# A change to a kernel

A Trainium2 kernel in raw Bass. Each change is traced through the code before it is run; then its result is given, and at the end why.

## The inputs

From the reference program:

~~~python
kernel_name = 'mk_adaln_ffn_d4_seqx_r8_c55d27'
~~~

The reference program's inputs, by name, type and shape:

~~~text
x: float32 [64, 32, 512]
itok_B_3_7: int32 [64]
itok_B_2_6: int32 [64]
itok_Bx16_0_63: int32 [64, 16]
itok_B_207_1644: int32 [64]
itok_B_0_30: int32 [64]
L0_cond_weight: float32 [8, 512, 512]
L0_ffn_gate_w: float32 [512, 8]
L0_ffn_up_w: float32 [512, 1024]
L0_ffn_down_w: float32 [1024, 512]
L0_ffn_fc1_w: float32 [512, 256]
L0_ffn_fc2_w: float32 [256, 512]
L0_ffn_expert_w: float32 [256, 256]
L0_ffn_ln_gamma: float32 [512]
L0_ffn_ln_beta: float32 [512]
L1_cond_W_gate: float32 [1376, 512]
L1_cond_W_up: float32 [1376, 512]
L1_cond_W_down: float32 [512, 1376]
L1_cond_A_gate: float32 [1, 16, 16, 512]
L1_cond_B_gate: float32 [1, 16, 1376, 16]
L1_cond_A_up: float32 [1, 16, 16, 512]
L1_cond_B_up: float32 [1, 16, 1376, 16]
L1_cond_A_down: float32 [1, 16, 16, 1376]
L1_cond_B_down: float32 [1, 16, 512, 16]
L1_ffn_W_base: float32 [512, 512]
L1_ffn_b_base: float32 [512]
L1_ffn_W_gate: float32 [8, 512]
L1_ffn_W_thr: float32 [1, 512]
L1_ffn_b_thr: float32 [1]
L1_ffn_A: float32 [8, 16, 512]
L1_ffn_B: float32 [8, 512, 16]
L2_cond_Wq: float32 [4096, 512]
L2_cond_Wk: float32 [1024, 512]
L2_cond_Wv: float32 [1024, 512]
L2_cond_Wo: float32 [512, 4096]
L2_cond_q_norm_w: float32 [128]
L2_cond_k_norm_w: float32 [128]
L2_cond_k_cache: float32 [64, 32, 8, 128]
L2_cond_v_cache: float32 [64, 32, 8, 128]
L2_ffn_W_base: float32 [512, 512]
L2_ffn_b_base: float32 [512]
L2_ffn_W_router: float32 [8, 512]
L2_ffn_A: float32 [8, 16, 512]
L2_ffn_B: float32 [8, 512, 16]
L3_cond_weights: float32 [32, 32, 32]
L3_ffn_W: float32 [512, 512]
L3_ffn_bias: float32 [512]
L3_ffn_A: float32 [16, 16, 512]
L3_ffn_Bf: float32 [16, 512, 16]
L3_ffn_coeffs: float32 [16]
L3_ffn_scales: float32 [16]
~~~

## The kernel

This version passes the check below. Parts that the changes do not touch are left out, as marked.

~~~python
from contextlib import ExitStack
import itertools
import numpy as np
import concourse.bass as bass
from concourse import mybir
F32 = mybir.dt.float32
F32R = mybir.dt.float32r
I32 = mybir.dt.int32
U32 = mybir.dt.uint32
ALU = mybir.AluOpType
ACT = mybir.ActivationFunctionType
AX = mybir.AxisListType.X
P = 128
NT = 16
NB = 64
# ... lines 16 to 19 left out
class Stage:
# ... lines 21 to 24 left out
    def sb(self, name, shape, dt=F32):
        return self.mem.enter_context(self.nc.sbuf_tensor(f"{self.name}_{name}", shape, dt))
    def ps(self, name, shape):
        return self.mem.enter_context(self.nc.psum_tensor(f"{self.name}_{name}", shape, F32))
    def pair(self, name, shape):
        return self.sb(name + "H", shape, F32R), self.sb(name + "L", shape, F32R)
    def sem(self, name):
        s = self.marks.enter_context(self.nc.semaphore(f"{self.name}_{name}"))
        self.sems.append(s)
        return s
    def slots(self, name, n, shape, dt=F32, each=1, sems=None, bufs=None):
        return Slots(self, name, n, shape, dt, each, sems, bufs)
    def const(self, name, shape, dt=F32):
        return self.sb(name, shape, dt), self.sem(name)
# ... lines 39 to 41 left out
class Slots:
    def __init__(self, st, name, n, shape, dt, each, sems, bufs):
        self.n, self.each = n, each
        self.bufs = bufs or [st.sb(f"{name}{i}", shape, dt) for i in range(n)]
        self.sems = sems or [st.sem(f"{name}{i}") for i in range(n)]
    def __getitem__(self, k):
        return self.bufs[k % self.n]
    def sem(self, k):
        return self.sems[k % self.n]
    def at(self, k, part=None):
        return 16 * (self.each * (k // self.n) + (part or self.each))
    def landed(self, k, part=None):
        return self.sem(k), self.at(k, part)
class Chain:
    def __init__(self, sem):
        self.sem, self.n = sem, 0
# ... lines 58 to 62 left out
class Weights:
    def __init__(self, st, n, cols, tiles, name="stage", pooled=True, own=0, bufs=None, sems=None):
        self.tiles, self.pooled, self.own = tiles, pooled, own
        self.raw = st.slots(name, n, [P, cols], bufs=bufs, sems=sems)
# ... lines 67 to 97 left out
class Front:
    def __init__(self, st, src, ident, ahead, dst, banks, sems=None, name="front", first=0, bufs=None):
        self.src, self.ident, self.dst, self.first = src, ident, dst, first
        self.nat = st.slots(name + "_nat", ahead, [P, D], sems=sems, bufs=bufs)
# ... lines 102 to 139 left out
def low_part(e, pair, src):
    return e.tensor_tensor(pair[1], src, pair[0].bitcast(F32), ALU.subtract)
# ... lines 142 to 147 left out
def l0_cond(nc, A, S):
    st = Stage(nc, "l0c")
    NG = NB // 4 + 7
    NL = 4 * NG
# ... lines 152 to 156 left out
    y = st.slots("y", 2, None, bufs=S["quarters"][0:2])
    idr, idr_in = st.const("idr", [NB, NB], I32)
    idc, idc_in = st.const("idc", [NB, 1], I32)
    iota, iota_in = room[0:NB, 9, 0:NL], st.sem("iota")
    icol, icol_in = st.const("icol", [NB, 1])
    row = room[0:NB, 8, 0:NL]
    val = st.sb("val", [NB, 8])
    m4, m4_in = room[0:NB, 10, :], st.sem("m4")
    m16, m16_in = st.const("m16", [NB, NT])
    pcol, pcol_in = st.const("pcol", [P, 1])
# ... lines 167 to 179 left out
    with nc.Block() as block:
        @block.sync
        def _(sp):
            sp.dma_start(idr[:, :], A["ids0"].rearrange("(a n) -> a n", a=1).broadcast_to([NB, NB])).then_inc(idr_in, 16)
            sp.dma_start(idc[:, :], A["ids0"].rearrange("(n a) -> n a", a=1)).then_inc(idc_in, 16)
            sp.dma_start(iota[:, :], A["iota544"][0:NB, 0:NL]).then_inc(iota_in, 16)
# ... lines 186 to 228 left out
        def _(dve):
# ... lines 230 to 250 left out
            for z in (idr_in, idc_in, iota_in, icol_in):
# ... lines 252 to 255 left out
            dve.scalar_tensor_tensor(row[:, 0:NB], row[:, 0:NB], 64.0, iota[:, 0:NB], ALU.mult, ALU.add).then_inc(*steps.mark())
# ... lines 257 to 264 left out
            dve.tensor_scalar(row[:, :], iota[:, :], val[:, 5:6], None, ALU.is_equal).then_inc(placed, 1)
# ... lines 266 to 326 left out
class Lead:
    def __init__(self, S, mem):
        def tile(name, shape, dt=F32R):
            return mem.enter_context(S["nc"].sbuf_tensor("lead_" + name, shape, dt))
# ... lines 331 to 338 left out
        self.banks = [mem.enter_context(S["nc"].psum_tensor(f"bank{i}", [P, D], F32)) for i in range(8)]
# ... lines 340 to 354 left out
def l0_ffn(nc, A, S, before):
    st = Stage(nc, "l0f")
# ... lines 357 to 369 left out
    gam, gam_in = st.const("gam", [P, D])
    bet, bet_in = st.const("bet", [P, D])
    def part(pair, name, k0, kn):
        return *sl(pair, S_, slice(k0, k0 + kn), S_), rows_of(A[name], k0, kn)
    w = Weights(st, 3, 1024, [part(up, "up", k, 1) for k in range(4)] +
                [part(ex, "exT", 0, 2), part(fc2, "fc2", 0, 2), part(fc1, "fc1", 0, 4),
                 (gw[:, :, 0:8], gw[:, :, 8:16], rows_of(A["gw"], 0, 4))] +
                [part(down, "down", 2 * k, 2) for k in range(4)], bufs=lead.ring)
# ... lines 378 to 381 left out
    w2 = Weights(st, 2, D, [(*lead.base[f][m], A[n][f].rearrange("p (k n) -> p k n", k=4))
                            for f in (2, 3, 0, 1) for m, n in enumerate(("wgT", "wuT"))] +
                 [(lead.aw[:, 8 * m:8 * m + 4, h], lead.aw[:, 8 * m + 4:8 * m + 8, h], rows_of(A[n], 0, 4)[:, :, h])
                  for m, n in enumerate(("agT", "auT")) for h in halves], name="stage2", pooled=False, bufs=front.nat.bufs[2:4])
    tokens = Front(st, S["x1"], ident, 2, lambda t: sl(fc1, S_, S_, slice(t * P, (t + 1) * P)), lead.banks[6:8],
                   name="tokens", bufs=front.nat.bufs[0:2])
# ... lines 388 to 391 left out
    subj, subj_in = st.const("subj", [1, NB], I32)
# ... lines 393 to 395 left out
        st.sem(n) for n in ("fc_mm", "lat_hi", "lat_lo", "gate_mm", "rows_set", "row_copied", "row_turned", "logit", "top", "pair_sum"))
# ... lines 397 to 425 left out
    with nc.Block() as block:
# ... lines 427 to 566 left out
        def _(dve):
# ... lines 568 to 581 left out
            for cb in range(4):
                for m in range(8):
# ... lines 584 to 588 left out
                    low_part(dve, sl(hT, S_, m, S_), r).then_inc(h_lo, 1)
                    if cb == 0:
# ... lines 591 to 593 left out
                        if m >= 6:
                            z = m - 6
                            dve.wait_ge(ex_hi, z + 1)
                            low_part(dve, sl(exf, S_, z, S_), front.ps[z][:, :, :].rearrange("p a n -> p (a n)")).then_inc(ex_lo, 1)
                    if cb == 3 and m < 4:
                        w2.low(dve, m)
                for m in range(2):
                    dve.wait_ge(lat_hi, 2 * cb + m + 1)
                    low_part(dve, sl(lat, S_, m, S_), bank(cb, 8 + m)[:, :]).then_inc(lat_lo, 1)
# ... lines 603 to 715 left out
def l1_up(nc, A, S, before):
    st = Stage(nc, "l1u")
# ... lines 718 to 723 left out
    raw = st.slots("raw", 2, None, each=16, sems=S["rows_in"], bufs=[lead.rows, st.sb("rows1", [P, 2, FT * P])])
# ... lines 725 to 732 left out
    w = Weights(st, 5, None, [(*base_tile(m, f), A[n][f].rearrange("p (k n) -> p k n", k=4))
                           for f in range(4, FT) for m, n in enumerate(("wgT", "wuT"))],
                pooled=False, bufs=S["quarters"] + [st.sb("stage4", [P, D])])
    def base_at(f):
        return 2 * f - 8
    front = Front(st, S["x1"], ident, 2, lambda t: sl(xT[t // 2 % 2], S_, S_, slice(t % 2 * P, (t % 2 + 1) * P)),
                  lead.banks[6:8], first=2, bufs=lead.nat)
    stacked, t_mm, masked, t_hi, t_lo = (st.sem(n) for n in ("stacked", "t_mm", "masked", "t_hi", "t_lo"))
# ... lines 741 to 760 left out
    def bank_free(pe, *key):
        u = use[key] - 6
        if u in (-3, -2, -1):
            pe.wait_ge(*{-3: (masked, 2), -2: (gated, 2), -1: (made, 2)}[u])
        if u >= 0:
            kind, c, i = used[u]
            if kind == "t":
                pe.wait_ge(masked, 2 * c + i + 1)
# ... lines 769 to 772 left out
    with nc.Block() as block:
# ... lines 774 to 811 left out
        def _(act):
# ... lines 813 to 817 left out
            def lora(c):
                for m in range(2):
                    act.wait_ge(masked, 2 * c + m + 1)
# ... lines 821 to 848 left out
        def _(dve):
# ... lines 850 to 859 left out
            def lora(c):
                for m in range(2):
# ... lines 862 to 865 left out
                    dve.tensor_tensor(tmp[m][:, :], bank("t", c, m), bm[:, :], ALU.mult).then_inc(masked, 1)
                    dve.wait_ge(t_hi, i + 1)
                    low_part(dve, sl(tp[c % 2], S_, m, S_), tmp[m][:, :]).then_inc(t_lo, 1)
            def stack(n):
                if n < len(steps):
# ... lines 871 to 873 left out
                    low_part(dve, sl(bs, S_, S_, fc), raw[c][:, :, fc]).then_inc(bs_lo, 1)
# ... lines 875 to 933 left out
def l1_down(nc, A, S, before):
    st = Stage(nc, "l1d")
    C = 256
    ids, ids_in = st.const("ids", [1, NB], I32)
# ... lines 938 to 942 left out
    bm, bm_in = st.const("bm", [P, C])
    pw = [st.ps(f"pw{i}", [P, D]) for i in range(8)]
    tmp = [st.sb(f"tmp{i}", [P, C]) for i in range(2)]
    raw = st.slots("r", 4, None, bufs=S["quarters"][2:4] + [st.sb(f"r{i}", [P, D]) for i in (2, 3)], sems=S["act_in"])
# ... lines 947 to 953 left out
    w = Weights(st, 4, None, [t for z in zip(base_tiles, lora_tiles) for t in z] +
                [(*sl(ahead.gates, S_, slice(k, k + 2), S_), rows_of(A[ahead.src], k, 2)) for k in (0, 2)], pooled=False,
                bufs=S["quarters"][0:2] + [st.sb(f"stage{i}", [P, D]) for i in (2, 3)], sems=S["wd_in"])
    a_hi, a_lo, a_used = (st.sem(n) for n in ("a_hi", "a_lo", "a_used"))
    stacked, t_mm, masked, t_hi, t_lo = (st.sem(n) for n in ("stacked", "t_mm", "masked", "t_hi", "t_lo"))
# ... lines 959 to 963 left out
    def bank_free(pe, cb, i):
        u = 6 * cb + i - 8
        if u >= 0:
# ... lines 967 to 969 left out
            else:
                pe.wait_ge(masked, 2 * cb + i - 3)
    with nc.Block() as block:
# ... lines 973 to 1041 left out
        def _(act):
# ... lines 1043 to 1057 left out
            def inner(cb):
                for q in range(2):
                    act.wait_ge(masked, 2 * cb + q + 1)
# ... lines 1061 to 1090 left out
        def _(dve):
            r = [dve.alloc_register(f"dvedn{m}") for m in range(8)]
            def low(cb, ks):
                for k in ks:
                    i = FT * cb + k
                    dve.wait_ge(a_hi, i + 1)
                    low_part(dve, sl(ap[i % NA], S_, S_), raw[i][:, :]).then_inc(a_lo, 1)
# ... lines 1098 to 1111 left out
            for cb in range(4):
                stack(2 * cb)
                stack(2 * cb + 1)
                for c in (2 * cb, 2 * cb + 1):
                    dve.wait_ge(b_hi, c + 1)
                    low_part(dve, sl(bd[c % 2], S_, S_), br[c][:, :]).then_inc(b_lo, 1)
# ... lines 1118 to 1124 left out
                else:
                    for t in range(3):
                        i = 4 * FT + t
                        dve.wait_ge(a_hi, i + 1)
                        low_part(dve, ahead.dT[t], raw[i][:, :].rearrange("p (k n) -> p k n", k=4)).then_inc(a_lo, 1)
# ... lines 1130 to 1134 left out
                for q in range(2):
# ... lines 1136 to 1138 left out
                    dve.tensor_tensor(tmp[q][:, :], bank(cb, 4 + q)[:, 0:C], bm[:, :], ALU.mult).then_inc(masked, 1)
                for q in range(2):
                    dve.wait_ge(t_hi, 2 * cb + q + 1)
                    low_part(dve, sl(td, S_, cs[q]), tmp[q][:, :]).then_inc(t_lo, 1)
        @block.tensor
        def _(pe):
# ... lines 1145 to 1152 left out
            def outer(cb):
# ... lines 1154 to 1160 left out
            for cb in range(4):
# ... lines 1162 to 1167 left out
                else:
                    for n in range(4):
# ... lines 1170 to 1174 left out
                        if n == 0:
                            outer(cb - 1)
# ... lines 1177 to 1183 left out
            outer(3)
# ... lines 1185 to 1194 left out
class Rope:
    def __init__(self, st, A, S):
        self.A, self.out = A, S["tabs"]
        self.posi, self.posi_in = st.const("posi", [P, NT], I32)
        self.pcol, self.pcol_in = st.const("pcol", [P, 1])
        self.invf, self.invf_in = st.const("invf", [P, 64])
        self.ws = [st.const(f"w{n}", [P, P]) for n in "qk"]
# ... lines 1202 to 1263 left out
class Tables:
    def __init__(self, st, A, S):
        self.A, self.x, self.ident = A, S["x2"], S["ident"][0]
# ... lines 1267 to 1279 left out
    def late(self, sp, tt, stores):
# ... lines 1281 to 1287 left out
    def on_vector(self, dve, tt, banks):
        if 13 <= tt < 15:
            t = tt - 13
            dve.wait_ge(self.hi, t + 1)
            low_part(dve, self.xT[t], banks[t][:, :].rearrange("p (k n) -> p k n", k=4)).then_inc(self.lo, 1)
# ... lines 1293 to 1315 left out
class Blocks:
    def __init__(self, st, A, S, w):
        self.A, self.w = A, w
        self.bd = S["bd"]
        self.wg, self.wg_in = S["wg"]
        self.jm, self.jm_in = st.const("jm", [P, 4])
        self.masked, self.hi, self.lo = st.sem("wx_masked"), st.sem("bd_hi"), st.sem("bd_lo")
    def wx(self, m):
        return self.w.raw.bufs[m // 2][:, 512 * (m % 2):512 * (m % 2) + 512].rearrange("p (t j d) -> p t j d", t=4, j=4)
    def fetch(self, sp):
        sp.dma_start(self.jm[:, :], self.A["jmask"]).then_inc(self.jm_in, 16)
    def mask(self, dve, m):
# ... lines 1328 to 1331 left out
        for j in range(4):
            dve.tensor_scalar(self.wx(m)[:, :, j, :], self.wg[:, 4 * m:4 * m + 4, :], self.jm[:, j:j + 1], None,
                              ALU.mult).then_inc(self.masked, 1)
    def high(self, act, m):
        act.wait_ge(self.masked, 4 * m + 4)
        act.activation(self.bd[0][:, 4 * m:4 * m + 4, :, :], self.wx(m), ACT.Copy).then_inc(self.hi, 1)
    def low(self, dve, m):
        dve.wait_ge(self.hi, m + 1)
        low_part(dve, sl(self.bd, S_, slice(4 * m, 4 * m + 4), S_, S_), self.wx(m)).then_inc(self.lo, 1)
# ... lines 1341 to 1348 left out
class Fold:
    def __init__(self, st, A, S):
        self.A, self.src = A, S["x3"]
        self.base, self.xn, self.xh, self.sides, self.mixed = S["base3"], S["xn"], S["xh"], S["sides"], S["mixed"]
        self.whole, self.whole_in = st.const("whole", [P, 4, D])
        self.araw, self.a_in = st.const("araw", [P, 2, D])
        self.braw, self.b_in = st.const("braw", [P, 2, D])
        self.a3, self.b3 = st.pair("a3", [P, 2, D]), st.pair("b3", [P, 2, D])
        self.cf, self.cf_in = st.const("cf", [P, 2])
        self.sc, self.sc_in = st.const("sc", [P, 2])
        self.cw, self.cw_set = st.const("cw", [P, 2])
# ... lines 1360 to 1363 left out
        A = self.A
# ... lines 1365 to 1368 left out
    def late(self, sp, tt, stores):
# ... lines 1370 to 1395 left out
    def on_vector(self, dve, tt, banks):
# ... lines 1397 to 1400 left out
        if tt == 4:
            dve.wait_ge(self.a_hi, 1)
            low_part(dve, sl(self.a3, S_, S_, S_), self.araw[:, :, :]).then_inc(self.a_lo, 1)
        if tt == 6:
            dve.wait_ge(self.b_hi, 1)
            low_part(dve, sl(self.b3, S_, S_, S_), self.braw[:, :, :]).then_inc(self.b_lo, 1)
        if 9 <= tt < 12:
            t = tt - 9
            dve.wait_ge(self.x_hi, t + 1)
            low_part(dve, sl(self.xh[t], S_, S_), self.xn[t][:, :]).then_inc(self.x_lo, 1)
# ... lines 1411 to 1416 left out
        if 12 <= tt < 16:
            k = tt - 12
            dve.wait_ge(self.base_hi, k + 1)
            low_part(dve, sl(self.base, S_, k, S_), self.whole[:, k, :]).then_inc(self.base_lo, 1)
# ... lines 1421 to 1434 left out
def moe(nc, A, S, before, kind, Beside):
    st = Stage(nc, f"moe{kind}")
# ... lines 1437 to 1461 left out
    w = Weights(st, 5, None, [(*sl(base, S_, slice(k, k + 1), S_), rows_of(A[f"base{kind}"], k, 1)) for k in range(4)] +
                [(*sl(bt, S_, S_, S_), A[f"bt{kind}"].unsqueeze(1))], pooled=False,
                bufs=S["quarters"] + [st.sb("stage4", [P, D])], sems=S["base_in"][kind])
    bias, bias_in = st.const("bias", [P, D])
    if kind == 1:
        bthr, bthr_in = st.const("bthr", [P, 1])
        hthr, halved = st.const("hthr", [P, 1])
        tanhed, widened = st.sem("tanhed"), st.sem("widened")
    else:
        iota, iota_in = st.const("iota", [P, 8])
# ... lines 1472 to 1475 left out
    with nc.Block() as block:
        @block.sync
        def _(sp):
# ... lines 1479 to 1495 left out
            else:
                sp.dma_start(iota[:, :], A["iota8"]).then_inc(iota_in, 16)
# ... lines 1498 to 1505 left out
            for tt in range(NT):
# ... lines 1507 to 1510 left out
                beside.late(sp, tt, xr)
# ... lines 1512 to 1566 left out
        def _(dve):
            steps = Chain(step)
            def parts(tt):
                if tt < NT:
                    dve.wait_ge(d_hi, tt - 2)
                    low_part(dve, sl(dT[tt % 8], S_, S_, S_), dr[tt - 3][:, :, :]).then_inc(d_lo, 1)
# ... lines 1573 to 1588 left out
            def top2_gates(tt, s, lg):
# ... lines 1590 to 1597 left out
                if tt == 0:
                    dve.wait_ge(iota_in, 16)
                dve.tensor_scalar(s[:, 40:48], iota[:, :], s[:, 24:25], None, ALU.is_equal).then_inc(*steps.mark())
                dve.wait_ge(*steps.last())
                dve.scalar_tensor_tensor(s[:, 48:56], iota[:, :], s[:, 25:26], s[:, 40:48], ALU.is_equal, ALU.add).then_inc(*steps.mark())
# ... lines 1603 to 1622 left out
            def lora(tt):
                if tt < NT:
                    dve.wait_ge(h_hi, tt + 1)
                    low_part(dve, sl(hT[tt % 4], S_, S_), pt[tt % 2][:, 0:P]).then_inc(h_lo, 1)
# ... lines 1627 to 1697 left out
def l2_qkv(nc, A, S, before):
    st = Stage(nc, "l2q")
    ident, _ = S["ident"]
    K0, (q0, q0_in), (kn0, kn0_in) = S["keys"], S["q0"], S["kn0"]
    xT = token_parts(S)
    wq = [(K0[:, 0:12, :, :].rearrange("p a z n -> p (a z n)").rearrange("p (k n) -> p k n", k=4),
           S["head"][:, :].rearrange("p (k n) -> p k n", k=4)), st.pair("w1", [P, 4, 768])]
    w = Weights(st, 3, None, [(*sl(wq[hg % 2], S_, slice(k, k + 1), S_), rows_of(A["wqkv"][hg], k, 1)) for hg in range(8) for k in range(4)],
                own=4, bufs=S["wq_raw"], sems=S["wq_in"])
    tab, tab_in = st.const("tab", [1, 16], I32)
# ... lines 1708 to 1727 left out
    st0, st0_in = S["stage"]
# ... lines 1729 to 1731 left out
    def key_part(i, z):
        if i < 4:
            return K0[:, 4 * i:4 * i + 4, z, :]
# ... lines 1735 to 1747 left out
    with nc.Block() as block:
        @block.sync
        def _(sp):
# ... lines 1751 to 1764 left out
            def page(j):
# ... lines 1766 to 1768 left out
                sp.dma_start(st0[:, j:j + 1, :], A["kT"][0, bass.ds(v, 1)].rearrange("a p n -> p a n")).then_inc(st0_in[j // 4], 16)
            def cache_pages(i):
                sp.wait_ge(part_lo, i - 3)
                sp.dma_start(st0[:, 4 * (i % 4):4 * (i % 4) + 4, :],
                             A["kT"][0, 4 * (i - 4):4 * (i - 3)].rearrange("a p n -> p a n")).then_inc(st0_in[i % 4], 16)
            r = [sp.alloc_register(f"sppage{m}") for m in range(8)]
            w.fetch(sp, 3)
            for k in range(10, 16):
                sp.wait_ge(*before_x.landed(k))
            x_tile(2)
            x_tile(3)
            sp.dma_start(tab[:, :], A["table"].rearrange("(a n) -> a n", a=1)[:, 0:16]).then_inc(tab_in, 16)
            for n, (hg, tt) in enumerate(steps):
                if n == 5 * NT:
                    sp.wait_ge(tab_in, 16)
                if n == 4 * NT + 8:
                    sp.dma_start(seqi[:, :], row_bc(A["seq"], NB)).then_inc(seqi_in, 16)
                    sp.dma_start(tabx[:, :], A["tabx"]).then_inc(tabx_in, 16)
                    sp.dma_start(pr[:, :], A["p8"]).then_inc(pr_in, 16)
                if hg == 5:
                    page(tt)
                if hg == 7 and tt >= 1:
                    cache_pages(tt + 3)
                if n == 7 * NT + 1:
                    sp.wait_ge(qkv_mm, 7 * NT)
                    sp.wait_ge(*qo.landed(3 * NT))
# ... lines 1795 to 1800 stand in the diff
                    w.fetch(sp, 4 * hg + 4 + begin[tt])
                sp.wait_ge(v_copied, n + 1)
                sp.dma_start(S["vn"][tt * P:(tt + 1) * P, hg * P:(hg + 1) * P], vs[n][:, :]).then_inc(vs.sem(n), 16)
                if n >= 2:
                    stores(n - 2)
                if n == 4 * NT:
                    before.clear(sp)
            cache_pages(19)
            stores(N - 2)
            stores(N - 1)
        @block.gpsimd
        def _(pool):
            for k in range(10, 16):
                pool.wait_ge(*before_x.landed(k))
            pool.memset(half[:, :], -0.5).then_inc(half_set, 1)
            pool.wait_ge(half_set, 1)
            for j in (1, 3):
                pool.wait_ge(tabs_in[j], 32)
            lo, hi = slice(0, 64), slice(64, P)
            for n, (hg, tt) in enumerate(steps):
                k = 4 * hg + 4 + finish.get(tt, -1)
                if hg < 7 and tt in finish and w.by_pool(k):
                    w.low(pool, k)
                q, r, f = qs[n % 2], rot[n % 2], r5[n % 3]
                pool.wait_ge(q_copied, n + 1)
                if n >= 2:
# ... lines 1827 to 1834 left out
        def _(act):
# ... lines 1836 to 1859 left out
            def keys(i):
# ... lines 1861 to 1865 left out
                act.activation(key_part(i, 0), st0[:, 4 * (i % 4):4 * (i % 4) + 4, :], ACT.Copy).then_inc(part_hi, 1)
# ... lines 1867 to 1898 left out
        def _(dve):
            def tokens(t):
                if t < NT:
                    dve.wait_ge(x_hi, t - 1)
                    low_part(dve, xT[t], bank("x", t)[:, 0:4, :]).then_inc(x_lo, 1)
            def turned_parts(n):
                ps = bank("q", n)
                dve.wait_ge(o_hi, 2 * n + 1)
                low_part(dve, [qo[n][:, :, z, :].rearrange("p b (h s) -> p h b s", h=4) for z in range(2)],
                         ps[:, 0:4, :].rearrange("p h (b s) -> p h b s", b=4)).then_inc(o_lo, 1)
                dve.wait_ge(o_hi, 2 * n + 2)
                low_part(dve, [ko[n][:, z, :] for z in range(2)], ps[:, 4, :]).then_inc(o_lo, 1)
            def keys(i):
                dve.wait_ge(part_hi, i + 1)
                low_part(dve, [key_part(i, z) for z in range(2)], st0[:, 4 * (i % 4):4 * (i % 4) + 4, :]).then_inc(part_lo, 1)
            for k in range(4):
                w.low(dve, k)
            for j in (0, 2):
                dve.wait_ge(tabs_in[j], 32)
            for n, (hg, tt) in enumerate(steps):
                q, r, f, s, o = qs[n % 2], rot[n % 2], r5[n % 3], sq[n % 2], qn[n % 3]
                if hg == 0:
                    tokens(tt + 2)
                k = 4 * hg + 4 + finish.get(tt, 0)
                if hg < 7 and tt in finish and not w.by_pool(k):
                    w.low(dve, k)
                dve.wait_ge(squared, n + 1)
                if n >= 3:
                    dve.wait_ge(scaled, 5 * (n - 2))
                dve.reduce_sum(f[:, 0:5], s[:, :, :], AX).then_inc(summed, 1)
                dve.wait_ge(summed, n + 1)
                dve.tensor_scalar(f[:, 5:10], f[:, 0:5], 1.0 / 128, 1e-6, ALU.mult, ALU.add).then_inc(varied, 1)
                if n >= 3:
                    dve.wait_ge(turned, n - 2)
                dve.tensor_tensor(o[:, 0:4, :].rearrange("p h (z d) -> p h z d", z=2), q[:, 0:4, :].rearrange("p h (z d) -> p h z d", z=2),
                                  cos_q[:, :, tt, :].unsqueeze(1).broadcast_to([P, 4, 2, 64]), ALU.mult).then_inc(cosed, 1)
                dve.tensor_tensor(o[:, 4, :].rearrange("p (z d) -> p z d", z=2), q[:, 4, :].rearrange("p (z d) -> p z d", z=2),
                                  cos_k[:, :, tt, :], ALU.mult).then_inc(cosed, 1)
                dve.wait_ge(cosed, 2 * n + 2)
                dve.wait_ge(turned_by, 4 * n + 4)
                dve.tensor_tensor(o[:, :, :], o[:, :, :], r[:, :, :], ALU.add).then_inc(joined, 1)
                if n >= 2:
# ... lines 1941 to 1946 stand in the diff
                if n in (5 * NT + 1, 5 * NT + 2):
                    h = n - 5 * NT - 1
                    dve.wait_ge(tabx_in, 16)
                    dve.wait_ge(pr_in, 16)
                    dve.tensor_scalar(rows[:, h, :], tabx[:, :], 8.0, pr[:, h:h + 1], ALU.mult, ALU.add).then_inc(looked, 1)
            turned_parts(N - 2)
            keys(16)
            turned_parts(N - 1)
            keys(17)
        @block.tensor
        def _(pe):
            def bank_free(*key):
                u = use[key] - 2
                if u >= 0:
                    kind, i = used[u]
                    if kind == "x":
                        pe.wait_ge(x_lo, i - 1)
                    else:
                        pe.wait_ge(o_lo, 2 * i + 2)
            def tokens(t):
                if t < NT:
                    pe.wait_ge(*nat.landed(t - 2))
                    bank_free("x", t)
                    for k in range(4):
                        i = pe.transpose(bank("x", t)[:, k, :], nat[t][:, k * P:(k + 1) * P], ident[:, :])
# ... lines 1972 to 1992 left out
                if tt == 0:
                    w.ready_to(pe, 4 * hg + 3)
                if n >= 2:
                    pe.wait_ge(v_copied, n - 1)
                for cols in columns:
                    i = part(n, range(4) if n else (3,), cols)
                i.then_inc(qkv_mm, 1)
                if n >= 2:
                    turn(n - 2)
            turn(N - 2)
            turn(N - 1)
    st.mem.close()
    before.marks.close()
    S["qkv_stores"] = qo, ko, vs
    return st
def l2_attn(nc, A, S, before):
    st = Stage(nc, "l2a")
    quads = st.slots("quads", 2, [P, 4, 256], each=2)
    combos = st.slots("combos", 1, [P, 4, 256])
    KV = 17 * 32
    G = 2 * NB
    U = G * 4
    LT, LV = 5, 6
    ident, _ = S["ident"]
    st0, st0_in = S["stage"]
# ... lines 2018 to 2024 stand in the diff
    Qr = st.slots("Q", 2, None, bufs=[q0, st.sb("Q1", [P, 4, 2, P], F32R)], sems=[q0_in, st.sem("Q1")])
    kr = st.slots("kn", 1, None, bufs=[kn0], sems=[kn0_in])
    Nr = st.slots("vn", 2, [P, 4, P], each=4)
    Br = [st.sb(f"B{i}", [P, KV]) for i in range(2)]
    ps_s = [st.ps(f"s{i}", [P, 1024]) for i in range(2)]
    ps_t = [st.ps(f"t{i}", [P, 4, P]) for i in range(2)]
    ps_x = [st.ps(f"x{i}", [P, D]) for i in range(2)]
    smr = [st.sb(f"sm{i}", [P, KV]) for i in range(2)]
    prr = [st.sb(f"p{i}", [P, KV]) for i in range(6)]
    pNr = [st.sb(f"pnew{i}", [P, P]) for i in range(3)]
    ptr = [st.sb(f"pt{i}", [P, 4, P]) for i in range(2)]
# ... lines 2036 to 2042 stand in the diff
    turned, new_turned, t_copied, new_copied, pv_mm, o_copied = (
        st.sem(n) for n in ("turned", "new_turned", "t_copied", "new_copied", "pv_mm", "o_copied"))
    change = {4 * (NB - 2) + 2: 4, 4 * (NB - 2) + 3: 5, 4 * (NB - 1): 6, 4 * (NB - 1) + 2: 7}
    def by_pool(n):
        return n == 5
    def chunk_done(e, n):
        if by_pool(n):
            e.wait_ge(chunk_g, 1)
        else:
            e.wait_ge(chunk_v, {3: 1, 4: 2, 6: 3, 7: 4}[n])
    def copied_v(g):
        return 4 * g + (6 if g >= NB else 0)
    def copied_g(g):
        return 12 * g - (6 if g >= NB else 0)
    def page_copies(e, r, g, js, mark):
        half, b = divmod(g, NB)
        K = Kr[g % 2]
        if g >= 2:
            e.wait_ge(score_mm, 4 * (g - 1))
        e.reg_load(r[0:len(js)], tab[0:1, b * 16 + js[0]:b * 16 + js[0] + len(js)])
        for m, j in enumerate(js):
            v = e.snap(r[m], min_val=0, max_val=63)
            e.tensor_copy(K[:, j:j + 1, :, :].rearrange("p a z n -> p a (z n)"),
                          Kall[:, bass.ds(v, 1), :, :].rearrange("p a z n -> p a (z n)")).then_inc(mark, 1)
    def chunk_tiles(n):
        half, m = divmod(n, 4)
        return [Kall[:, 16 * m:16 * m + 16, z, :] for z in range(2)]
    late = slice(8, 16)
# ... lines 2071 to 2089 left out
                i - LT if 0 <= i - LT < U else None, i - LV if 0 <= i - LV < U else None)
    with nc.Block() as block:
        @block.sync
        def _(sp):
            def start_chunk(n):
                half, m = divmod(n, 4)
                buf, sem = stage[n % 3]
                if n >= 6:
                    chunk_done(sp, n - 3)
                sp.dma_start(buf[:, :, :], A["kT"][half, 16 * m:16 * m + 16].rearrange("a p n -> p a n")).then_inc(sem, 16)
            def fetch(g):
                half, b = divmod(g, NB)
                if b % 4 == 0:
                    if g:
                        sp.wait_ge(keyed, g)
                    sp.dma_start(kn0.rearrange("p h z x -> p h (z x)").bitcast(F32), S["kn"][half, b // 4]).then_inc(kr.sem(g // 4), 16)
                if g >= 2:
                    sp.wait_ge(score_mm, 4 * (g - 1))
                sp.dma_start(Qr[g][:, :, :, :].rearrange("p h z x -> p h (z x)").bitcast(F32), S["qT"][half, b]).then_inc(Qr.sem(g), 16)
            def fetch_new_values(g):
                half, b = divmod(g, NB)
                if g >= 2:
                    sp.wait_ge(pv_mm, 4 * (g - 1))
                else:
                    sp.wait_ge(cleared, g + 1)
# ... lines 2115 to 2121 stand in the diff
                    sp.wait_ge(*r.landed(k))
            for i in range(U + LV):
                sc, nm, tr, pv = units(i)
                if pv is not None and pv % 8 == 7:
                    k = pv // 8
                    sp.wait_ge(o_copied, pv + 1)
                    sp.dma_start(pair_at(k)[:, 0:2, :], quads[k][:, 0:2, :]).then_inc(quads.sem(k), 16)
                    sp.dma_start(pair_at(k)[:, 2, :], quads[k][:, 3, :]).then_inc(quads.sem(k), 16)
                if pv is not None and pv % 8 == 2 and pv >= 8:
                    store_combos(sp, pv // 8 - 1)
                if sc is not None:
                    g, hg = divmod(sc, 4)
                    if hg == 1:
                        fetch_new_values(g)
                    if hg == 0 and g + 1 < G:
                        fetch(g + 1)
                    if sc in (4, 8, 12):
                        start_chunk(sc // 4 + 3)
                    if change.get(sc) == 4:
                        start_chunk(7)
                    if sc == U // 2:
                        before.clear(sp)
                    if sc == U - 40:
                        chunk_done(sp, 6)
                        sp.dma_start(st0[:, :, :].rearrange("p (k a) n -> p k (a n)", k=8),
                                     A["wo4"][0:8, :, 3, :].rearrange("k p n -> p k n")).then_inc(S["wo_in"], 16)
                    if sc == U - 2:
                        sp.wait_ge(pages_v, copied_v(G - 1))
                        sp.wait_ge(pages_g, copied_g(G - 1))
                        for q, last in enumerate((NB // 4, 3 * NB // 4)):
                            for k in (last - 2, last - 1):
                                sp.wait_ge(*quads.landed(k))
                            S["parts"].fetch(sp, q)
        @block.gpsimd
        def _(pool):
            r = [pool.alloc_register(f"poolpage{m}") for m in range(12)]
# ... lines 2158 to 2165 stand in the diff
                    pool.wait_ge(pv_mm, 4 * (g - 1))
# ... lines 2167 to 2172 stand in the diff
                g, hg = divmod(sc, 4)
                if hg == 1 and g:
                    values(g)
                if hg == 2 and g % 2 and g >= 3:
                    combine(pool, (g - 3) // 2)
                n = g + 1
                if n < G and n != NB and hg == 0:
                    page_copies(pool, r, n, range(4, 16), pages_g)
                if change.get(sc) == 5:
                    low(5)
                if change.get(sc) == 7:
                    for m in range(4, 8):
                        chunk_done(pool, m)
                    page_copies(pool, r, n, range(10, 16), pages_g)
        @block.scalar
        def _(act):
            def high(n):
                buf, sem = stage[n % 3]
                act.wait_ge(sem, 32 if n == 7 else 16)
                act.wait_ge(pages_v, copied_v(NB - 1))
                act.wait_ge(pages_g, copied_g(NB - 1))
                act.activation(chunk_tiles(n)[0], buf[:, :, :], ACT.Copy).then_inc(chunk_hi, 1)
            for z in st0_in:
                act.wait_ge(z, 128)
            act.activation(chunk_tiles(3)[0][:, late, :], st0[:, late, :], ACT.Copy).then_inc(chunk_hi, 1)
# ... lines 2198 to 2215 left out
                    act.wait_ge(maxed, sc + 1)
                    if sc >= 6:
                        act.wait_ge(turned, sc - 5)
                    act.activation(prr[sc % 6][:, :].rearrange("p (k g j) -> p g k j", k=4, j=8),
                                   smr[sc % 2][:, :].rearrange("p (g k j) -> p g k j", k=4, j=8), ACT.Exp, bias=s[:, 1:2], scale=-1.0,
                                   accum_out=s[:, 2:3]).then_inc(exped, 1)
                    if sc in change:
                        high(change[sc])
        @block.vector
        def _(dve):
            r = [dve.alloc_register(f"dvepage{m}") for m in range(8)]
            def low(n):
                dve.wait_ge(chunk_hi, n - 2)
                low_part(dve, chunk_tiles(n), stage[n % 3][0][:, :, :]).then_inc(chunk_v, 1)
            def new_keys(g):
                half, b = divmod(g, NB)
                dve.wait_ge(*kr.landed(g // 4))
                if g >= 2:
                    dve.wait_ge(score_mm, 4 * (g - 1))
                dve.tensor_copy(Kr[g % 2][:, 16, :, :].rearrange("p z (h s) -> p h z s", h=4),
                                kn0[:, :, :, 32 * (b % 4):32 * (b % 4) + 32]).then_inc(keyed, 1)
            def mask(g):
                half, b = divmod(g, NB)
                if g:
                    new_keys(g)
# ... lines 2241 to 2249 stand in the diff
                sc, nm, tr, pv = units(i)
                if sc is not None:
                    g, hg = divmod(sc, 4)
                    s = str_[sc % 4]
                    dve.wait_ge(score_mm, sc + 1)
                    dve.wait_ge(masked, g + 1)
                    if sc >= 2:
                        dve.wait_ge(exped, sc - 1)
                    if sc >= 4:
                        dve.wait_ge(newed, sc - 3)
# ... lines 2260 to 2265 stand in the diff
                    g, hg = divmod(nm, 4)
                    s, p = str_[nm % 4], prr[nm % 6]
                    dve.wait_ge(exped, nm + 1)
                    dve.reciprocal(s[:, 3:4], s[:, 2:3]).then_inc(inverted, 1)
                    dve.wait_ge(inverted, nm + 1)
                    p4 = p[:, :].rearrange("p (k n) -> p k n", k=4)
                    dve.tensor_scalar(p4[:, :, 0:P], p4[:, :, 0:P], s[:, 3:4], None, ALU.mult).then_inc(scaled, 1)
                    if hg == 0 and g >= 3:
                        dve.wait_ge(new_turned, g - 2)
                    dve.tensor_scalar(pNr[g % 3][:, 32 * hg:32 * hg + 32].rearrange("p (k j) -> p k j", k=4), p4[:, :, P:136],
                                      s[:, 3:4], None, ALU.mult).then_inc(newed, 1)
                if tr is not None and tr % 4 == 0:
                    g = tr // 4
                    dve.wait_ge(new_turned, g + 1)
                    if g >= 2:
                        dve.wait_ge(pv_mm, 4 * (g - 1))
                    dve.tensor_copy(pnr[g % 2][:, :], ps_x[tr % 2][:, 0:P]).then_inc(new_copied, 1)
                if sc is not None:
                    g, hg = divmod(sc, 4)
                    n = g + 1
                    if n < G and n != NB:
                        if hg < 2:
                            page_copies(dve, r, n, (range(2), range(2, 4))[hg], pages_v)
                        if hg == 2:
                            mask(n)
                    if sc in change and not by_pool(change[sc]):
                        low(change[sc])
                    if change.get(sc) == 7:
                        for m in range(4, 8):
                            chunk_done(dve, m)
                        page_copies(dve, r, n, range(5), pages_v)
                        page_copies(dve, r, n, range(5, 10), pages_v)
                        mask(n)
        @block.tensor
        def _(pe):
            for i in range(U + LV):
                sc, nm, tr, pv = units(i)
                if sc is not None:
# ... lines 2304 to 2310 left out
                    if hg == 0:
                        pe.wait_ge(*Qr.landed(g))
                        pe.wait_ge(pages_v, copied_v(g))
                        pe.wait_ge(pages_g, copied_g(g))
                        pe.wait_ge(keyed, g + 1)
# ... lines 2316 to 2334 left out
                if pv is not None:
                    g, hg = divmod(pv, 4)
                    V, vn, pt, px = Vr[g], Nr[g], ptr[pv % 2], ps_x[pv % 2]
# ... lines 2338 to 2340 left out
                    if hg == 0:
                        pe.wait_ge(*Vr.landed(g))
                        pe.wait_ge(*Nr.landed(g))
# ... lines 2344 to 2352 left out
class Parts:
    def __init__(self, S, sems):
        self.ao, self.sems = S["ao"], sems
        self.bufs = [S["nc"].alloc_sbuf_tensor_at(f"part{i}", [P, 4096], F32, offset=S["cache_at"] + 16384 * i)[:, :] for i in range(4)]
# ... lines 2357 to 2361 left out
    def fetch(self, sp, q):
        p, h, n = self.keys[q]
        c = (1, 0, 5, 3, 4, 2, 6)[p]
        sp.dma_start(self.bufs[q % 4].rearrange("p (k x) -> p k x", k=8),
                     self.ao[h, 8 * n:8 * n + 8, :, c].rearrange("k p j x -> p k (j x)")).then_inc(self.sems[q % 4], 16)
    def landed(self, q):
        return self.sems[q % 4], 16 * (q // 4 + 1)
    def tile(self, q, head):
        return self.bufs[q % 4].rearrange("p (b h s) -> p b h s", b=16, h=8)[:, :, head, :]
# ... lines 2371 to 2373 left out
    def landed(self, i):
        cb, m = divmod(i, 4)
        return self.sems[m // 2][cb // 2], 16
def l2_out(nc, A, S, before):
    st = Stage(nc, "l2o")
# ... lines 2379 to 2381 left out
    st0 = S["stage"][0]
    w = Weights(st, 2, None, [(*ahead.gates, rows_of(A[ahead.src], 0, 4))], pooled=False,
                bufs=[st0[:, 8 * i:8 * i + 8, :].rearrange("p a n -> p (a n)") for i in range(2)])
    blocks = Blocks(st, A, S, w)
    head = nc.alloc_sbuf_tensor_at("wr_head", [P, 3072], F32, offset=S["head_at"])
    early = st0[:, :, :].rearrange("p (k a) n -> p k (a n)", k=8)
# ... lines 2388 to 2397 left out
        st.sem(n) for n in ("x_copied", "y_copied", "x_added", "y_added", "joined", "finished"))
# ... lines 2399 to 2451 left out
    with nc.Block() as block:
# ... lines 2453 to 2572 left out
        def _(dve):
            def low(s):
                if s < N:
                    p, k, ns = steps[s]
                    dve.wait_ge(w_hi, s + 1)
                    low_part(dve, sl(wp[s % 4], S_, S_), raw_of(s)[:, 0, :]).then_inc(w_lo, 1)
                    for z, n in enumerate(ns):
                        t = tile_at[s] + z
                        dve.wait_ge(b_hi, t + 1)
                        low_part(dve, [y[:, :].rearrange("p (b s) -> p b s", s=32) for y in bp[t % 6]],
# ... lines 2583 to 2611 left out
            for s in range(N):
# ... lines 2613 to 2621 left out
                if s >= N - 3:
                    t = s - N + 3
                    dve.wait_ge(dr_hi, t + 1)
                    low_part(dve, [z.rearrange("p k n -> p (k n)") for z in ahead.dT[t]], dr[t][:, :]).then_inc(dr_lo, 1)
# ... lines 2626 to 2655 left out
def l3(nc, A, S, before):
    st = Stage(nc, "l3")
    base, sides = S["base3"], S["sides"]
    bias, bias_in = st.const("bias", [P, D])
# ... lines 2660 to 2665 left out
        st.sem(n) for n in ("x_hi", "x_lo", "biased", "c_mm", "c_half", "c_sum", "c_hi", "c_lo", "out_mm", "added"))
    before_x = S["x3_stores"]
    with nc.Block() as block:
# ... lines 2669 to 2727 left out
        def _(dve):
            def tokens(tt):
                if tt < NT:
                    dve.wait_ge(x_hi, tt - NF + 1)
                    low_part(dve, sl(xh[tt % 4], S_, S_), xn[tt][:, :]).then_inc(x_lo, 1)
# ... lines 2733 to 2736 left out
            def mixed(tt):
                if tt < NT:
                    dve.wait_ge(c_hi, tt + 1)
                    low_part(dve, sl(cT[tt % 3], S_, S_, S_), cs[tt % 3][:, :, :]).then_inc(c_lo, 1)
# ... lines 2741 to 2772 left out
def build(nc, A, out):
    def dram(name, shape, dt=F32):
        return nc.dram_tensor(name, shape, dt, kind="Internal").ap()
    S = {"y0": dram("s_y0", (P * (NB // 4 + 7), D))}
# ... lines 2777 to 2786 left out
        S[n] = dram("s_" + n, (2048, D))
    outer = ExitStack()
    with outer:
        S["wg"] = (outer.enter_context(nc.sbuf_tensor("wg", [P, NT, 32], F32)), outer.enter_context(nc.semaphore("wgs")))
        S["gather_in"] = [outer.enter_context(nc.semaphore(f"gather_in{i}")) for i in range(4)]
        S["values_in"] = [outer.enter_context(nc.semaphore(f"values_in{i}")) for i in range(2)]
        S["lanes"] = outer.enter_context(nc.sbuf_tensor("lanes", [P, NT], I32))
        S["ident"] = (outer.enter_context(nc.sbuf_tensor("ident", [P, P], F32)), outer.enter_context(nc.semaphore("s_ident")))
        S["stage"] = (outer.enter_context(nc.sbuf_tensor("stage", [P, 16, P], F32)),
                      [outer.enter_context(nc.semaphore(f"s_stage{i}")) for i in range(4)])
        S["quarters"] = [S["stage"][0][:, 4 * i:4 * i + 4, :].rearrange("p a n -> p (a n)") for i in range(4)]
        S["wd_in"], S["act_in"] = ([outer.enter_context(nc.semaphore(f"s_{n}{i}")) for i in range(4)] for n in ("wd", "act"))
        S["wo_in"] = outer.enter_context(nc.semaphore("s_wo"))
        S["base_in"] = {kind: [outer.enter_context(nc.semaphore(f"s_base{kind}{i}")) for i in range(5)] for kind in (1, 2)}
        st = l0_cond(nc, A, S)
        with ExitStack() as early:
            S["nc"], S["rows_in"] = nc, [outer.enter_context(nc.semaphore(f"rows_in{i}")) for i in range(2)]
            S["lead"] = Lead(S, early)
            st = l0_ffn(nc, A, S, st)
            st = l1_up(nc, A, S, st)
        stage = ExitStack()
        S["keys"] = stage.enter_context(nc.sbuf_tensor("keys", [P, 17, 2, P], F32R))
        S["ahead"] = Ahead(S["keys"][:, :, :, :].rearrange("p a z n -> p (a z n)"), 1)
        st = l1_down(nc, A, S, st)
        S["cache_at"] = nc.sbuf_base
        S["cache"] = stage.enter_context(nc.sbuf_tensor("cache", [P, NB, 2, P], F32R))
        S["lookup"] = [stage.enter_context(nc.sbuf_tensor(n, shape, dt)) for n, shape, dt in (
# ... lines 2814 to 2819 stand in the diff
        with ExitStack() as mid:
            S["rope"] = [mid.enter_context(nc.sbuf_tensor(n, [P, 2, NT, 64], F32)) for n in ("cosq", "sinq", "cosk", "sink")]
            S["wq_raw"] = [mid.enter_context(nc.sbuf_tensor(f"wqraw{i}", [P, 768], F32)) for i in range(3)]
            S["wq_in"] = [outer.enter_context(nc.semaphore(f"wq_in{i}")) for i in range(3)]
            st = moe(nc, A, S, st, 1, Tables)
            st = l2_qkv(nc, A, S, st)
        S["parts"] = Parts(S, [outer.enter_context(nc.semaphore(f"parts_in{i}")) for i in range(4)])
        st = l2_attn(nc, A, S, st)
        S["ahead"] = Ahead(S["keys"][:, :, :, :].rearrange("p a z n -> p (a z n)"), 2)
        with stage, ExitStack() as mid:
            S["sides"] = mid.enter_context(nc.sbuf_tensor("sides", [P, NT, 2, P], F32R))
            S["bd"] = tuple(S["sides"][:, :, z, :].rearrange("p t (j d) -> p t j d", j=4) for z in range(2))
            st = l2_out(nc, A, S, st)
            room = S["cache"][:, :, :, :].rearrange("p a z n -> p (a z n)")
            S["base3"] = tuple(room[:, 2048 * z:2048 * z + 2048].rearrange("p (k n) -> p k n", k=4) for z in range(2))
            S["xh"] = [tuple(home[:, at + D * z:at + D * z + D] for z in range(2))
                       for home, at in ((room, 4096), (room, 5120), (S["head"], 0), (S["head"], 1024))]
            S["xn"] = Slots(None, "xn", 8, None, None, 2, [outer.enter_context(nc.semaphore(f"s_xn{i}")) for i in range(8)],
                            [mid.enter_context(nc.sbuf_tensor(f"xn{i}", [P, D], F32)) for i in range(8)])
            S["mixed"] = [mid.enter_context(nc.psum_tensor(f"mixed{i}", [P, 2 * D], F32)) for i in range(2)]
            st = moe(nc, A, S, st, 2, Fold)
            l3(nc, A, S, st)
def kernel(**inputs):
    import concourse.bacc as _bacc
    from concourse.bass_utils import run_bass_kernel_spmd as _run
    nc = _bacc.Bacc("TRN2", target_bir_lowering=False, num_devices=1)
# ... lines 2846 to 2881 left out
    iota = np.concatenate([np.arange(512), np.full(32, -3e38)]).astype(np.float32)
    by_rest = lambda a: a.reshape(a.shape[:-1] + (8, 4)).swapaxes(-1, -2)
    keypos = by_rest(iota.reshape(17, 32)).reshape(544)
    col2 = lambda a: c(np.repeat(a, 16).reshape(2, P).T)
    arrays.update({
        "seq": seq, "seqcol": c(np.repeat(seq.reshape(NT, 4), 32, axis=1).T),
        "pcol": c((np.arange(P) % 32).astype(np.float32).reshape(P, 1)),
        "invf": c(np.broadcast_to(invf, (P, 64))), "iota544": c(np.broadcast_to(iota, (P, 544))),
        "keypos": c(np.broadcast_to(keypos, (P, 544))),
# ... lines 2891 to 2908 left out
    A = {n: nc.dram_tensor("in_" + n, a.shape, mybir.dt.from_np(a.dtype), kind="ExternalInput").ap()
         for n, a in arrays.items()}
# ... lines 2911 to 2914 left out
~~~

## The check

Each version is built for the chip and then run in the instruction-level simulator with its race detector on. The run must end, and the outputs must be finite and agree with the reference within bounds. A version can fail by a data race, a semaphore race, a deadlock, NaN or inf, wrong values, a read of memory that it has not written, or a refusal by the build. The simulator fills memory that was never written with NaN and refuses most reads of bytes that still belong to an earlier tile.

## Change 1, to the kernel above

~~~diff
--- before.py
+++ after.py
@@ -1795,6 +1795,7 @@
                     sp.dma_start(q0.rearrange("p h z x -> p h (z x)").bitcast(F32), S["qT"][0, 0]).then_inc(q0_in, 16)
                     sp.wait_ge(*ko.landed(3 * NT))
                     sp.dma_start(kn0.rearrange("p h z x -> p h (z x)").bitcast(F32), S["kn"][0, 0]).then_inc(kn0_in, 16)
+                    sp.dma_start(S["iota"][0][:, :], A["keypos"]).then_inc(S["iota"][1], 16)
                 if hg == 0:
                     x_tile(tt + 4)
                 if hg < 7 and tt in begin:
@@ -1941,6 +1942,9 @@
                     turned_parts(n - 2)
                 if hg == 7:
                     keys(tt)
+                if n == 7 * NT + 6:
+                    dve.wait_ge(kn0_in, 16)
+                    dve.tensor_copy(K0[:, 16, :, :].rearrange("p z (h s) -> p h z s", h=4), kn0[:, :, :, 0:32]).then_inc(S["keyed"], 1)
                 if n == 5 * NT:
                     dve.wait_ge(seqi_in, 16)
                     dve.tensor_copy(seq[:, :], seqi[:, :]).then_inc(looked, 1)
@@ -2018,7 +2022,7 @@
     stage = [(st0, st.sem("stage0"))] + [st.const(f"stage{i}", [P, 16, P]) for i in (1, 2)]
     Kall, K0, (q0, q0_in), (kn0, kn0_in) = S["cache"], S["keys"], S["q0"], S["kn0"]
     tab, tab_in = st.const("tab", [1, NB * 16], I32)
-    iota, iota_in = st.const("iota", [P, KV])
+    iota, iota_in = S["iota"]
     _, seq, _, _, rows = S["lookup"]
     Kr = [K0, st.sb("K1", [P, 17, 2, P], F32R)]
     Vr = st.slots("V", 2, [P, 4 * D], sems=S["values_in"])
@@ -2036,7 +2040,8 @@
     pnr = [st.sb(f"pn{i}", [P, P]) for i in range(2)]
     str_ = [st.sb(f"st{i}", [P, 8]) for i in range(4)]
     chunk_hi, chunk_v, chunk_g = (st.sem(n) for n in ("chunk_hi", "chunk_v", "chunk_g"))
-    pages_v, pages_g, keyed, masked, cleared = (st.sem(n) for n in ("pages_v", "pages_g", "keyed", "masked", "cleared"))
+    pages_v, pages_g, masked, cleared = (st.sem(n) for n in ("pages_v", "pages_g", "masked", "cleared"))
+    keyed = S["keyed"]
     score_mm, maxed, exped = (st.sem(n) for n in ("score_mm", "maxed", "exped"))
     inverted, scaled, newed = (st.sem(n) for n in ("inverted", "scaled", "newed"))
     combined = st.sem("combined")
@@ -2115,7 +2120,6 @@
                 for h in range(4):
                     sp.dma_start(Nr[g][32 * h:32 * h + 32, h, :],
                                  S["vn"][b * 32:(b + 1) * 32, (4 * half + h) * P:(4 * half + h + 1) * P]).then_inc(Nr.sem(g), 16)
-            sp.dma_start(iota[:, :], A["keypos"]).then_inc(iota_in, 16)
             sp.dma_start(tab[:, :], A["table"].rearrange("(a n) -> a n", a=1)).then_inc(tab_in, 16)
             for r in S["qkv_stores"]:
                 for k in range(8 * NT - 2, 8 * NT):
@@ -2158,8 +2162,6 @@
             def low(n):
                 pool.wait_ge(chunk_hi, n - 2)
                 low_part(pool, chunk_tiles(n), stage[n % 3][0][:, :, :]).then_inc(chunk_g, 1)
-            for z in Nr.bufs:
-                pool.memset(z[:, :, :], 0.0).then_inc(cleared, 1)
             def values(g):
                 half, b = divmod(g, NB)
                 if g >= 2:
@@ -2167,6 +2169,8 @@
                 pool.indirect_dma_start(Vr[g][:, :], None, A["v"],
                                         bass.IndirectOffsetOnAxis(ap=rows[:, half, b:b + 1], axis=0)).then_inc(Vr.sem(g), 16)
             values(0)
+            for z in Nr.bufs:
+                pool.memset(z[:, :, :], 0.0).then_inc(cleared, 1)
             pool.wait_ge(tab_in, 16)
             chunk_done(pool, 3)
             for sc in range(U):
@@ -2241,9 +2245,6 @@
                 if g >= 2:
                     dve.wait_ge(maxed, 4 * (g - 1))
                 dve.tensor_scalar(Br[g % 2][:, :], iota[:, :], seq[:, b:b + 1], -1e30, ALU.is_ge, ALU.mult).then_inc(masked, 1)
-            new_keys(0)
-            dve.wait_ge(chunk_hi, 1)
-            low_part(dve, [z[:, late, :] for z in chunk_tiles(3)], st0[:, late, :]).then_inc(chunk_v, 1)
             dve.wait_ge(iota_in, 16)
             mask(0)
             for i in range(U + LV):
@@ -2260,6 +2261,8 @@
                     dve.tensor_tensor_reduce(out=smr[sc % 2][:, :], in0=ps_s[sc % 2][:, 224:768], in1=Br[g % 2][:, :], scale=-SCALE,
                                              scalar=3e38, op0=ALU.add, op1=ALU.min, accum_out=s[:, 1:2]).then_inc(maxed, 1)
                     if sc == 0:
+                        dve.wait_ge(chunk_hi, 1)
+                        low_part(dve, [z[:, late, :] for z in chunk_tiles(3)], st0[:, late, :]).then_inc(chunk_v, 1)
                         chunk_done(dve, 3)
                         dve.wait_ge(tab_in, 16)
                 if nm is not None:
@@ -2814,6 +2817,8 @@
             ("seqi", [P, NB], I32), ("seq", [P, NB], F32), ("tabx", [P, NB], I32), ("pr", [P, 2], F32), ("rows", [P, 2, NB], I32))]
         S["head_at"] = nc.sbuf_base
         S["head"] = stage.enter_context(nc.sbuf_tensor("head", [P, 3072], F32R))
+        S["iota"] = (nc.alloc_sbuf_tensor_at("keypos", [P, 17 * 32], F32, offset=S["head_at"] + 8192), outer.enter_context(nc.semaphore("s_iota")))
+        S["keyed"] = outer.enter_context(nc.semaphore("s_keyed"))
         for i, n in enumerate(("q0", "kn0")):
             S[n] = (S["head"][:, 1024 * i:1024 * i + 1024].rearrange("p (h z x) -> p h z x", h=4, z=2),
                     outer.enter_context(nc.semaphore(f"s_{n}")))
~~~

### Trace

1. The diff, hunk by hunk.
   - `l2_qkv` sync: at `n == 7 * NT + 1`, after the `kn0` load, a DMA of `A["keypos"]` into `S["iota"][0]`, +16 on its semaphore.
   - `l2_qkv` vector: at `n == 7 * NT + 6`, a wait on `kn0_in` and a copy of `kn0[:, :, :, 0:32]` into `K0[:, 16]`, +1 on `S["keyed"]`.
   - `l2_attn`: `iota` and `keyed` now come from `S`. The local tensor and two local semaphores go.
   - `l2_attn` sync: the `keypos` DMA is removed.
   - `l2_attn` gpsimd: the two `Nr` memsets move behind `values(0)`.
   - `l2_attn` vector: `new_keys(0)` is removed. The `late` low part and its `chunk_hi` wait move into `sc == 0`, after the first reduce.
   - `build`: `keypos` [P, 544] F32 at `head_at + 8192`, plus two outer semaphores.

2. Bytes of the new tensor. `head` is 3072 × 4 = 12288 bytes per partition. `q0` takes 0..4096 and `kn0` takes 4096..8192. `keypos` is 17 × 32 × 4 = 2176 bytes, so 8192..10368. It is inside `head`, clear of both views, and adds no space. `alloc_sbuf_tensor_at` is already used in this form by `Parts` and `wr_head`, with `[:, :]` indexing. The [P, 544] shape matches `A["keypos"]`.

3. Does the `keypos` DMA overwrite weights still being read? `wq[0]` has its low part in the whole of `S["head"]`, and even `hg` uses it. The last even one is 6, steps 96..111. PE increments `qkv_mm` once per step, and sync has `sp.wait_ge(qkv_mm, 7 * NT)`, 112, so step 111 has completed. Group 7 uses `w1`. No later `w.low` targets `head`, since tiles 28..31 belong to group 7. The `qkv_mm` wait stands before all three loads, so it covers this one.

4. Is `keypos` overwritten before its last read? The readers are `mask(g)` in `l2_attn`, up to g = 127. During that block sync writes `tab`, `kn0`, `Qr[g]` (bytes 0..4096 for even g), the stage buffers, `Nr`, and `S["parts"]` at `cache_at`. None of these reaches `head` bytes 8192 and above. `wr_head` reuses it in a later stage, after the attention block. The first read is behind `dve.wait_ge(iota_in, 16)`, and exactly one DMA adds 16. That semaphore belongs to `outer`, so `before.clear(sp)`, which clears the previous stage's semaphores, does not include it.

5. The new copy's source. `kn0` is written by the DMA that gives `kn0_in` 16, and the copy waits for 16. As the Trainium skill's page on DMA says, only the full 16 means all data landed. The DMA itself waits `ko.landed(3 * NT)`, step 48, the last of steps 0, 16, 32 and 48 that form `kn[0, 0]`. For g = 0, `new_keys` had the same slice (b = 0 gives 0:32) and the same view of `Kr[0]`, which is `K0`. Shapes: [P, 4, 2, 32] on both sides.

6. The new copy's destination: who else touches `K0[:, 16]` in `l2_qkv`? `wq[0]` high takes pages 0:12. `key_part(i, z)` for i < 4 takes pages 0..15. Page 16 is outside both. Lines 1708 to 1727 and 1729 to 1731 are left out, so nothing more can be said of other aliases; no printed line uses page 16 there. `Ahead` on the same tensor serves the stage before, in another block.

7. Can the vector wait on `kn0_in` hang? Vector reaches step 118 and runs `keys(6)` first. That needs `part_hi` 7, hence `cache_pages(6)`, which sync issues at tt = 3, step 115. So sync has already passed step 113, where `kn0` was requested. Sync at step 113 needs `part_lo` 1 (from `keys(0)` at step 112), `qkv_mm` 112 and old stores. None depends on vector step 118. No cycle.

8. Counts of `keyed`. The qkv copy gives 1. In attention `mask(g)` calls `new_keys(g)` for g ≥ 1, so after g = 1 it is 2 and after g = 127 it is 128. PE waits `keyed` g + 1: 1 at g = 0, 2 at g = 1, 128 at the end. Sync's `fetch(4)` waits 4, meaning the copies for g = 0..3 are complete before `kn0` is rewritten. `keyed` is also an outer semaphore, so the clear at `sc == U // 2` (reached after the counts are in use) does not zero it. Only vector increments it.

9. Removed waits. `new_keys(0)` carried `kr.landed(0)`, that is `kn0_in` 16. `new_keys(1)` repeats it. `new_keys(2)` overwrites `K0[:, 16]` after `score_mm` 4, the four score steps of g = 0.

10. The moved `late` part: does anything before `sc == 0` need `chunk_v` 1? Vector waits `score_mm` 1; PE for g = 0 needs Q, `copied_v(0)` = 0, `copied_g(0)` = 0 and `keyed` 1. None is `chunk_v`. `chunk_hi` 1 is scalar's first work, behind only the `st0_in` waits of 128, whose DMAs belong to the previous stage. Then vector writes the low part and `chunk_done(dve, 3)` waits `chunk_v` 1, in that order. Vector's own `page_copies` for n = 1 start later in the same iteration. Gpsimd has `chunk_done(pool, 3)` ahead of its copies and only starts later.

11. Is `st0` rewritten under the delayed read? Stage 0 is refilled by `start_chunk(6)` at sc = 12, where `chunk_done(sp, 3)` waits `chunk_v` 1. Chunks 4 and 5 go to stages 1 and 2. `low(4)` still makes `chunk_v` 2. The low part neither reads nor writes what the preceding reduce writes (`smr`, `s[:, 1:2]`) and does not write what that reduce reads, so no same-engine hazard arises between those neighbours.

12. Gpsimd order. `values(0)` uses `rows` and `Vr[0]`, neither touched by the memsets. Sync's `fetch_new_values(g)` waits `cleared` g + 1 at g = 0, 1, and both memsets precede every gpsimd wait in the printed code (`tab_in`, chunk 3). `values(0)` has no `pv_mm` wait as g < 2. No cycle with sync, which needs `cleared` only at sc = 1 and sc = 5.

13. Semaphore number: two move from the attention stage to `outer`, so at attention the total is unchanged. In `l2_qkv` it rises by two; the total cannot be formed from printed lines.

14. Weighing. No printed line yields a fault. The riskiest new access is the `keypos` DMA into the tail of `head`, closed by `sp.wait_ge(qkv_mm, 7 * NT)`. Next is the early copy into `K0[:, 16]`, closed by `kn0_in` and by the page ranges 0:12 and 0:16. What remains is an unseen alias of page 16. The forecast is a pass.

Verdict before the run: it passes the check (chance of passing: 88 in 100).

### Result

The version failed with a data race.

~~~text
RaceCondition: Single-core race (core 0)
WRITE(l2a_st0) without proper synchronization with prior op READ(l2q_qo1) that updates l2q_qo1 to 1024, but this WRITE only waited on l2q_qo1 >= 1008 since its last clear or decrement (88 increments before that are not counted). The prior op is SDMA packets on HWDGE queue of SP (qSPDynamicHW) engines 0,1,2,3,4,5,6,7,8,9,10,11,12,13,14,15 (#1125 on engine 0).
Prior Instruction I-17934 :  SP DMACopy wait:S[l2q_o_lo]>=255 out=[dt.float32@s_qT_set+16253696:[[1024, 128], [131072, 4], [1, 256]]] in=[dt.float32@l2q_qo1_set:[[1024, 128], [256, 4], [1, 256]]] queue=qSPDynamicHW mode=Copy oob_is_err=True cce_op=AluOpType.bypass single_packet=False ant_dge_precooked=True  update:S[l2q_qo1]+=16
Current Instruction I-48558 : DVE TENSOR_TENSOR_REDUCE_ADD_MIN wait:S[l2a_masked]>=1 out=[dt.float32@l2a_sm0_set:[[544, 128], [1, 544]], dt.float32@l2a_st0_set+1:[[8, 128], [1, 1]]] in=[dt.float32@l2a_s0_set+224:[[1024, 128], [1, 544]], dt.float32@l2a_B0_set:[[544, 128], [1, 544]], 300000000000000000000000000000000000000, -0.08838834764831843] isa_opcode=174 verify=True op_name=TENSOR_TENSOR_REDUCE_ADD_MIN rd1_en=True subdim=0 shape=CustomDveShape.TTSS imm2=0.0 row=1 perf_max=0 stateful=False 
~~~

## Trying a fix

The message sets the first `sc == 0` reduce, which writes `l2a_st0`, against the store of step 127, which reads `l2q_qo1` and brings its semaphore to 1024. Vector holds only 1008, the store before it. The two tiles share bytes. Before the change vector waited for a `keypos` DMA that sync issued after `stores(N - 1)`. On each shared ring its write follows the store's read, so `iota_in` 16 ordered vector behind that read. Change 1 issues this DMA at `n == 7 * NT + 1`, ahead of the last stores, so the same wait proves nothing about them. Sync's own `r.landed(k)` waits do not hold vector. The `ko` and `vs` stores lost the same cover. A repair has to give vector the landing of all these stores before its first attention write. Waiting there keeps the early load, and scalar's softmax writes follow through `maxed`.

~~~diff
--- before.py
+++ after.py
@@ -2246,4 +2246,7 @@
                     dve.wait_ge(maxed, 4 * (g - 1))
                 dve.tensor_scalar(Br[g % 2][:, :], iota[:, :], seq[:, b:b + 1], -1e30, ALU.is_ge, ALU.mult).then_inc(masked, 1)
+            for z in S["qkv_stores"]:
+                for k in range(8 * NT - 2, 8 * NT):
+                    dve.wait_ge(*z.landed(k))
             dve.wait_ge(iota_in, 16)
             mask(0)
~~~

Vector now waits for the final counts of `qo`, `ko` and `vs`, the same waits sync makes, so the reduce follows every store read. The stores need nothing from attention, so no cycle arises, and `before.clear(sp)` comes much later. No space or semaphore is added. The risk is a hidden second race: PE now passes `keyed` 1 from the previous stage, and removing the local `iota` shifted the later tiles. The first score already ran clean, which favours a pass. Chance of passing: 83 in 100.

The patched version passed the check.

The pass bears out that vector lacked proof that the last stores had finished reading; the patched version was not run on a chip. The patch cures the race with real waits and keeps the early `keypos` load and `K0[:, 16]` copy. Compared with change 1, it puts `mask(0)` behind the landing of those stores. The message names only `l2q_qo1`, so the need for the `ko` and `vs` waits, and for waiting ahead of `mask(0)`, is not proven. The try's sentence that a repair has to give vector the landing of all these stores is too strict: proof that their reads are done is enough.

## Why change 1 failed

The Trainium skill's DMA page says that when a later descriptor on one engine's queue completes, an earlier one has finished reading, though not necessarily writing, and that a 128-partition tile uses all 16 engines. While the `keypos` load stood after the last stores, that rule made `iota_in` cover their reads. `st.mem.close()` in `l2_qkv` frees their buffers without proving those reads done. On a chip the store in flight could put reduce results into `qT`.

The trace in hindsight. Step 9, "Removed waits", counted only what `new_keys(0)` carried. Step 4 accepted `dve.wait_ge(iota_in, 16)` because one DMA adds 16, without asking what else that wait proved when the DMA stood after the last stores. Steps 3 and 4 checked only who reads and writes the bytes of `head` that `keypos` occupies. No step asked who tells vector that `qo`, `ko` and `vs` are free. The missing order could be seen in the printed code: `S["qkv_stores"] = qo, ko, vs`, with waits for the last of those stores only on sync in the printed lines of `l2_attn`, while vector's remaining path to the first reduce (`iota_in`, `score_mm` 1) rests on loads issued before `stores(N - 1)`. That `l2a_st0` and `l2q_qo1` share bytes is known from the message, since the lines that allocate `qo` are left out.

The removed `st.const("iota", [P, KV])` shortens the attention stage's allocation by 2176 bytes, and no step followed the later tensors to their new offsets. The patched version passes with those offsets. Step 14's "No printed line yields a fault" was false, since the printed lines left vector without an order after the last stores. Its claim that only an unseen alias of page 16 remained was false too.

To carry over. When a load is moved earlier on its DMA queue across stores from buffers that the next stage reuses, check whether the wait on that load was also what proved those stores had finished reading. Recheck the offsets of tensors allocated after any tensor that is removed.
